# A change to a kernel

A Trainium2 kernel in raw Bass. Each change is traced through the code before it is run; then its result is given, and at the end why.

## The inputs

The reference program's inputs, by name, type and shape:

~~~text
L0_attn_x: float32 [4, 2048, 256]
L0_attn_c_attn_w: float32 [768, 256]
L0_attn_c_attn_b: float32 [768]
L0_attn_q2l_w: float32 [32, 16]
L0_attn_q2l_b: float32 [32]
L0_attn_kv2l_w: float32 [32, 16]
L0_attn_kv2l_b: float32 [32]
L0_attn_l2o_w: float32 [16, 32]
L0_attn_l2o_b: float32 [16]
L0_attn_wqk_w: float32 [32, 32]
L0_attn_wqk_b: float32 [32]
L0_attn_cproj_w: float32 [256, 256]
L0_attn_cproj_b: float32 [256]
L0_ffn_rw1: float32 [256, 1024]
L0_ffn_rb1: float32 [1024]
L0_ffn_rw2: float32 [1024, 8]
L0_ffn_rb2: float32 [8]
L0_ffn_ew1: float32 [8, 256, 1024]
L0_ffn_eb1: float32 [8, 1024]
L0_ffn_ew2: float32 [8, 1024, 256]
L0_ffn_eb2: float32 [8, 256]
~~~

## The kernel

This version passes the check below. Parts that the changes do not touch are left out, as marked.

~~~python
from contextlib import ExitStack
import numpy as np
import concourse.bass as bass
from concourse import mybir
F32 = mybir.dt.float32
F32R = mybir.dt.float32r
BF16 = mybir.dt.bfloat16
U32 = mybir.dt.uint32
ALU = mybir.AluOpType
ACT = mybir.ActivationFunctionType
AX = mybir.AxisListType
P = 128
B, T, C = 4, 2048, 256
N = B * T
H, HD, L = 16, 16, 32
HG = P // L
G = H // HG
CH = 512
NC = T // CH
TT = CH // P
KC = C // P
# ... lines 22 to 34 left out
    def sem(self, name):
        return self.ctx.enter_context(self.nc.semaphore(f"{self.stage}_{name}"))
def project_heads(nc, a, d):
# ... lines 38 to 40 left out
    with ExitStack() as ctx:
        s = Scope(nc, ctx, "proj")
        sb, ps, sem = s.sb, s.ps, s.sem
# ... lines 44 to 82 left out
        consts_in = sem("consts_in")
        filled = sem("filled")
        folded = sem("folded")
# ... lines 86 to 110 left out
        loads = [
# ... lines 112 to 139 left out
        def _(pool):
            def load(chunk, buf):
                pool.dma_start(xt[:, buf], xt_src[chunk]).then_inc(xt_in[buf], 16)
            def low_x(c):
# ... lines 144 to 151 left out
                if more:
                    pool.wait_ge(x_split, chunks(c, 1, 1))
                    load(nxt, buf)
# ... lines 155 to 161 left out
            load(0, 0)
            load(1, 1)
# ... lines 164 to 166 left out
        def _(sp):
            for dst, src in loads:
                sp.dma_start(dst, src).then_inc(consts_in, 16)
# ... lines 170 to 192 left out
        def _(pe):
            pe.wait_ge(consts_in, 16 * len(loads))
# ... lines 195 to 199 left out
            last.then_inc(folded, 1)
            nc.tensor.matmul(fin_q[:, 0:G], fold_q[:], b_cq[:], start=True, stop=True)
            nc.tensor.matmul(fin_q[:, G:2 * G], fold_k[:], b_ck[:], start=True, stop=True)
            nc.tensor.matmul(fin_k[:, 0:P], rot[:, 0], wqk[:], start=True, stop=True).then_inc(folded, 1)
# ... lines 204 to 247 left out
        def _(act):
# ... lines 249 to 274 left out
            act.wait_ge(consts_in, 16 * len(loads))
# ... lines 276 to 281 left out
        def _(dve):
# ... lines 283 to 286 left out
            dve.wait_ge(consts_in, 16 * len(loads))
            dve.wait_ge(folded, 2)
# ... lines 289 to 292 left out
            for high, _, src in split:
                nc.vector.tensor_copy(high, src).then_inc(high_weights, 1)
            nc.vector.tensor_copy(rot_r[:], rot[:, 1]).then_inc(weights_ready, 1)
            for i, (high, low, src) in enumerate(split):
                dve.wait_ge(high_weights, i + 1)
                nc.vector.tensor_tensor(low, src, high.bitcast(F32), ALU.subtract).then_inc(weights_ready, 1)
            nc.vector.tensor_scalar(b_q[:], fin_q[:, 0:G], b_small[:, 0:1], None, ALU.add).then_inc(weights_ready, 1)
            nc.vector.tensor_scalar(b_k[:], fin_q[:, G:2 * G], b_small[:, 1:2], None, ALU.add).then_inc(weights_ready, 1)
            dve.wait_ge(filled, 3)
            dve.wait_ge(weights_ready, WEIGHTS)
            def rope(c):
# ... lines 304 to 307 left out
                for i, (x, bias, table, dst) in enumerate(outs):
# ... lines 309 to 312 left out
                    nc.vector.scalar_tensor_tensor(dst, lat[par][x][:], bias[:, g:g + 1], table[:, at],
                                                   ALU.add, ALU.mult).then_inc(roped, 1)
            def finish(c):
# ... lines 316 to 318 left out
                nc.vector.tensor_tensor(k_full[:, par], fin_k[:], k_cos[:, c[1] % OPS], ALU.add).then_inc(k_full_done, 1)
# ... lines 320 to 326 left out
            def values(c):
                buf = c[1] // G % 2
                for pair in range(2):
                    dve.wait_ge(v_ready, chunks(c, 2, pair + 1))
                    dve.wait_ge(v_out[buf], chunks(c, 16 * G, FREE, bufs=2))
                    for t in range(2):
                        last = nc.vector.tensor_tensor(
                            v_tok[:, buf, 2 * pair + t, :, 0:HD],
                            v_ps[pair][:, t, :].rearrange("p (h e) -> p h e", e=HD),
                            b_v[:].rearrange("p (h e) -> p h e", e=HD), ALU.add)
# ... lines 337 to 350 left out
KS = [(p, c, kt) for p in range(2) for c in range(NC) for kt in range(TT * (c + 1))]
KSG = len(KS) // 2
MU = [(c, j, t, kb) for c in range(NC) for j in range(HG) for t in range(TT) for kb in range(c + 1)]
MUG = len(MU)
PER_STEP = MUG // KSG
LEAD = 5 * HG * TT
CHUNK_END = [TT * (c + 1) * (c + 2) // 2 for c in range(NC)]
MU_END = [HG * TT * (c + 1) * (c + 2) // 2 for c in range(NC)]
def maxima_ending(k):
    done = LEAD + PER_STEP * (k + 1)
# ... lines 361 to 364 left out
def attend(nc, a, d):
    ITS = SLOTS // 2
    NK = len(KS)
    with ExitStack() as ctx:
        s = Scope(nc, ctx, "att")
        sb, ps, sem = s.sb, s.ps, s.sem
# ... lines 371 to 385 left out
        score_ps = [ps(f"score{i}", [P, CH]) for i in range(3)]
# ... lines 387 to 389 left out
        consts_in = sem("consts_in")
# ... lines 391 to 400 left out
        exped = sem("exped")
# ... lines 402 to 411 left out
        loads = [(mask_f[:], a["mask"]), (ident[:], a["ident"])]
# ... lines 413 to 415 left out
        def misc_uses():
            out = []
            for k in range(NK):
# ... lines 419 to 423 left out
            if maxima_ending(NK - 1) is not None:
                out.append(("max", maxima_ending(NK - 1)))
# ... lines 426 to 432 left out
        def max_bank(u):
            return (u - LEAD) % 3
        uses = misc_uses()
        assert len(uses) == MISC_BODY, uses
        def first_of_chunk(k):
            return KS[k][2] == 0
        def chunk_step(k):
            return NC * KS[k][0] + KS[k][1]
        def last_step(n):
            return (n // NC) * KSG + CHUNK_END[n % NC]
        def load(sp, slot, par, c):
            for dst, f in ((q_st[0:L, c], 0), (q_st[L:2 * L, c], 0), (q_st[2 * L:3 * L, c], 1),
                           (k_st[0:L, par, c], 2), (k_st[L:2 * L, par, c], 3), (k_st[2 * L:3 * L, par, c], 2)):
                sp.dma_start(dst.bitcast(F32), qk_src[slot, c, f]).then_inc(loaded[c], 16)
            sp.dma_start(v_st[:, par, c], d["v"][slot, c]).then_inc(loaded[c], 16)
        def put_shift(sp, m):
            for row, src in ((3 * L, max_high), (3 * L + 1, max_low)):
                sp.dma_start(q_st[row:row + 1, m % NC].rearrange("p j (t n) -> p (j t) n", n=P).bitcast(F32),
                             src[:, m % 2].bitcast(F32)).then_inc(shift_in[m % 2], 16)
        @block.sync
        def _(sp):
            for dst, src in loads:
                sp.dma_start(dst, src).then_inc(consts_in, 16)
            for c in range(NC):
                load(sp, 0, 0, c)
# ... lines 458 to 460 left out
            with sp.Fori(0, B) as b, sp.Fori(0, G // 2) as gp:
# ... lines 462 to 464 left out
                for k in range(NK + 1):
                    n = chunk_step(k - 1) if k else None
                    if k and (k == NK or first_of_chunk(k)):
                        sp.wait_ge(weighted, it * NK + k)
                        load(sp, slot[n // NC + 1], (n // NC + 1) % 2, n % NC)
                    m = maxima_ending(k - 1) if k else None
                    if m is not None:
                        sp.wait_ge(max_split, it * (2 * NC) + (m + 1 + FREE))
                        put_shift(sp, m)
                    n = 2 * NC - 1 if k == NK else sums_at(k)
                    if n is not None:
                        sp.wait_ge(y_done, it * (2 * NC) + (n + 1 + FREE))
                        sp.dma_start(d["y"][b, n % NC, :, :, bass.ds(cols[n // NC], HG * HD)],
                                     y[:, n % 2].rearrange("p t j e -> p t (j e)")).then_inc(y_out[n % 2], 16)
            for i in range(2):
                sp.wait_ge(y_out[i], 16 * ITS * NC + FREE)
            for c in range(NC):
                sp.wait_ge(loaded[c], 112 * (SLOTS + 1))
            for i in range(2):
                sp.wait_ge(shift_in[i], 32 * (ITS * NC + 1))
        @block.tensor
        def _(pe):
            def max_unit(base, u, wait_free=True):
                group, r = divmod(u, MUG)
                c, j, t, kb = MU[r]
                par = group % 2
                if r == 0 or MU[r - 1][0] != c:
                    pe.wait_ge(loaded[c], base * (2 * 112) + 112 * (group + 1))
                if wait_free:
                    pe.wait_ge(unit_reduced, base * (2 * MUG) + (u - 1 if (u - LEAD) % (2 * MUG) < 2 else u - 2))
                width = CH if kb < c else (t + 1) * P
                out = max_ps[max_bank(u)]
                last = nc.tensor.matmul(out[:, 0:width], q_st[0:3 * L, c, j, t * P:(t + 1) * P],
                                        k_st[0:3 * L, par, kb, j, 0:width], start=True, stop=(kb < c))
                if kb == c:
                    last = nc.tensor.matmul(out[:, width - P:width], ident_b[:], mask[:], start=False, stop=True)
                last.then_inc(unit_scored, 1)
            def misc_free(it, use):
                before = [what for what, _ in uses[:max(use - MISC_HEAD, 0)]]
                if use:
                    pe.wait_ge(max_split, it * (2 * NC) + ((min(use, MISC_HEAD) + before.count("max")) + FREE))
                if use >= MISC_HEAD:
                    pe.wait_ge(y_done, it * (2 * NC) + (before.count("sum") + FREE))
            def transpose_max(it, m, use):
                pe.wait_ge(max_combined, it * (2 * NC) + (m + 1))
                misc_free(it, use)
                nc.tensor.transpose(misc[0:HG * TT, 0:P], neg_max[:, m % 2], ident[:]).then_inc(misc_ready, 1)
            def turn_sums(it, n, use):
                pe.wait_ge(acc_read, it * (2 * NC) + (n + 1))
                misc_free(it, use)
                for t in range(TT):
                    last = nc.tensor.transpose(misc[:, t * P:(t + 1) * P], y_raw[:, n % 2, t * P:(t + 1) * P], ident[:])
                last.then_inc(misc_ready, 1)
# ... lines 518 to 532 stand in the diff
                p, c, kt = KS[k]
                diag = kt >= TT * c
                pe.wait_ge(exped, exps_through(HG * (k + 1)))
                if diag:
                    before = (NC * p + c) * TT + (kt - TT * c)
                    pe.wait_ge(masked, it * (2 * NC * TT) + (before + 1))
                if kt == 0 and k:
                    pe.wait_ge(acc_read, it * (2 * NC) + (NC * p + c))
                q0 = max(kt - TT * c, 0) * P
                for j in range(HG):
                    last = nc.tensor.matmul(acc[j * L:(j + 1) * L, q0:CH], v_st[:, p, kt // TT, kt % TT, j * L:(j + 1) * L],
                                            probs[:, k % 4, j, q0:CH], start=(kt == 0), stop=(kt == TT * (c + 1) - 1),
                                            skip_group_check=True)
                last.then_inc(weighted, 1)
            pe.wait_ge(consts_in, 16 * len(loads))
            pe.wait_ge(ones_set, 3)
            for u in range(LEAD):
                max_unit(0, u, wait_free=(u >= 2))
# ... lines 551 to 570 stand in the diff
                if maxima_ending(NK - 1) is not None:
                    transpose_max(it, maxima_ending(NK - 1), MISC_HEAD + use)
                    use += 1
                turn_sums(it, 2 * NC - 1, MISC_HEAD + use)
        @block.scalar
        def _(act):
            def read_acc(it, n):
                act.wait_ge(weighted, it * NK + last_step(n))
                act.wait_ge(y_done, it * (2 * NC) + (max(n - 1, 0) + FREE))
                nc.scalar.activation(y_raw[:, n % 2], acc[:], ACT.Copy).then_inc(acc_read, 1)
            with act.Fori(0, ITS) as it:
                for k in range(NK):
                    p, c, kt = KS[k]
                    q0 = max(kt - TT * c, 0) * P
                    if k >= 4:
                        act.wait_ge(weighted, it * NK + (k - 3))
                    for j in range(HG):
                        act.wait_ge(scored, it * (HG * NK) + (HG * k + j + 1))
                        nc.scalar.activation(probs[:, k % 4, j, q0:CH], score_ps[(HG * k + j) % 3][:, q0:CH],
                                             ACT.Exp).then_inc(exped, 1)
                    if k and first_of_chunk(k):
                        read_acc(it, chunk_step(k) - 1)
                read_acc(it, 2 * NC - 1)
        @block.gpsimd
        def _(pool):
            zero = pool.to_reg(0.0)
            with pool.Fori(0, ITS) as it:
                for k in range(NK):
                    p, c, kt = KS[k]
                    if kt < TT * c:
                        continue
                    q0 = (kt - TT * c) * P
                    pool.wait_ge(exped, it * (HG * NK) + HG * (k + 1))
                    pool.sem_inc(edge_due, 1)
                    edge = probs[:, k % 4, :, q0:q0 + P]
                    nc.gpsimd.affine_select(out=edge, in_=edge, pattern=[[0, HG], [1, P]], compare_op=ALU.is_ge,
                                            fill=zero, base=0, channel_multiplier=-1).then_inc(masked, 1)
        @block.vector
        def _(dve):
            nc.vector.memset(k_st[3 * L:3 * L + 2].bitcast(F32), 1.0).then_inc(ones_set, 1)
            dve.wait_ge(consts_in, 16 * len(loads))
            nc.vector.tensor_copy(mask[:], mask_f[:]).then_inc(ones_set, 1)
            nc.vector.tensor_copy(ident_b[:], ident[:]).then_inc(ones_set, 1)
            def reduce_unit(base, u):
                r = u % MUG
                c, j, t, kb = MU[r]
                m = NC * (u // MUG) + c
                width = CH if kb < c else (t + 1) * P
                dve.wait_ge(unit_scored, base * (2 * MUG) + (u + 1))
                nc.vector.tensor_reduce(partial_max[:, m % 2, j * TT + t, kb:kb + 1], max_ps[max_bank(u)][:, 0:width],
                                        AX.X, ALU.max).then_inc(unit_reduced, 1)
            def combine_max(base, m, units):
                dve.wait_ge(unit_reduced, base * (2 * MUG) + units)
# ... lines 624 to 642 left out
            for u in range(LEAD):
# ... lines 644 to 648 left out
            with dve.Fori(0, ITS) as it:
                use = 0
                for k in range(NK):
                    for i in range(PER_STEP):
                        reduce_unit(it, LEAD + PER_STEP * k + i)
# ... lines 654 to 659 left out
                    if maxima_ending(k) is not None:
                        combine_max(it, maxima_ending(k), LEAD + PER_STEP * (k + 1))
                if maxima_ending(NK - 1) is not None:
                    split_max(it, maxima_ending(NK - 1), MISC_HEAD + use)
# ... lines 664 to 666 left out
SUBS = 2
DROPPED = 65536
def mix_and_route(nc, a, d, keep_on_chip):
# ... lines 670 to 673 left out
    with ExitStack() as ctx:
        s = Scope(nc, ctx, "mix")
        sb, ps, sem = s.sb, s.ps, s.sem
# ... lines 677 to 681 left out
        cproj_b = sb("cproj_b", [P, C])
# ... lines 683 to 689 left out
        fold8 = sb("fold8", [P, E])
        before_f = sb("before_f", [P, P])
        before = sb("before", [P, P], BF16)
        ones_b = sb("ones_b", [P, P], BF16)
        rev = sb("rev", [P, E])
        head_map = sb("head_map", [64, 64])
        bias_col = sb("bias_col", [64, P])
        ones = sb("ones", [64, P])
        w_out = sb("w_out", [P, KC, C])
        b_out = sb("b_out", [P, C])
        eps = sb("eps", [P, 1])
        zero_rows = sb("zero_rows", [P, 2048])
        yr = sb("yr", [P, SUBS, TT, C])
        yt = sb("yt", [P, KC, CH])
        xr = sb("xr", [P, SUBS, TT, C])
        xb = sb("xb", [P, SUBS, TT, C])
        z = sb("z", [P, SUBS, TT, C])
        x1 = sb("x1", [P, ROUND, TT, C])
        stats = sb("stats", [P, SUBS, TT, 6])
        moments = sb("moments", [P, SUBS, TT, 2])
        std = sb("std", [P, SUBS, TT])
        rstd = sb("rstd", [P, SUBS, TT])
        shift = sb("shift", [P, SUBS, TT])
        x1t_high = sb("x1t_high", [P, KC, CH], F32R)
        x1t_low = sb("x1t_low", [P, KC, CH], F32R)
        hid = sb("hid", [P, MC, CH])
        l2 = sb("l2", [P, CH])
        logits = sb("logits", [P, TT, E])
        rest = sb("rest", [P, TT, E])
        top = sb("top", [P, 2, TT])
        cand = sb("cand", [P, 2, TT, E])
        rank = sb("rank", [P, 2, TT])
        hot = sb("hot", [P, 2, TT, E])
        hot_b = sb("hot_b", [P, SUBS, TT, E], BF16)
        seen = sb("seen", [P, E])
        seen_add = sb("seen_add", [P, E])
        seen_b = sb("seen_b", [P, SUBS, E], BF16)
        at_pos = sb("at_pos", [P, 2, TT, E])
        pos = sb("pos", [P, 2 * TT])
        fits = sb("fits", [P, 2 * TT])
        slot = sb("slot", [P, 2 * TT])
        off = sb("off", [P, 2 * TT])
        clipped = sb("clipped", [P, 2 * TT])
        scatter_idx = sb("scatter_idx", [P, SUBS, 2 * TT], U32)
        mix_ps = [ps(f"mix{i}", [P, 2, C]) for i in range(2)]
        xt_ps = [ps(f"xt{i}", [P, CH]) for i in range(2)]
# ... lines 736 to 741 stand in the diff
        disp_zeroed = sem("disp_zeroed")
        chunk_in = [sem(f"chunk_in{i}") for i in range(SUBS)]
        biased = sem("biased")
        mixed = sem("mixed")
        z_done = sem("z_done")
        stats_done = sem("stats_done")
        moments_done = sem("moments_done")
        aggr_due = sem("aggr_due")
        std_done = sem("std_done")
        rstd_done = sem("rstd_done")
        norm_ready = sem("norm_ready")
        x1_done = sem("x1_done")
        turned = sem("turned")
        high_done = sem("high_done")
        rw1_split = sem("rw1_split")
        turned_copied = sem("turned_copied")
        x1t_split = sem("x1t_split")
        hid_ready = sem("hid_ready")
        hid_done = sem("hid_done")
        l2_ready = sem("l2_ready")
        l2_copied = sem("l2_copied")
        logits_ready = sem("logits_ready")
        step_done = sem("step_done")
        hot_done = sem("hot_done")
        pos_ready = sem("pos_ready")
        pos_read = sem("pos_read")
        slots_done = sem("slots_done")
        scatter_due = sem("scatter_due")
        scattered = [sem(f"scattered{i}") for i in range(ROUND)]
        rows_free = sem("rows_free")
        x1_out = [sem(f"x1_out{i}") for i in range(ROUND)]
        for free in (z_done, turned_copied, l2_copied, pos_read, *x1_out, hid_ready, logits_ready, x1_done,
                     hid_done, mixed, x1t_split):
            nc.sync.sem_inc(free, FREE)
        nc.sync.sem_inc(rows_free, ROUND)
        block = ctx.enter_context(nc.Block())
        loads = [
            (l2o[:], a["l2o"]), (kv2l[:], a["kv2l"]), (kv2l_b[:], a["kv2l_b"]), (l2o_b[:], a["l2o_b"]),
            (cproj[:], a["cproj_t"].rearrange("(g r) n -> r g n", r=64)), (cproj_b[:], a["cproj_b"]),
            (rw1[:], a["rw1"].rearrange("(k p) n -> p k n", p=P)), (rb1[:], a["rb1"]),
# ... lines 782 to 787 stand in the diff
        x_src = a["x"].rearrange("(i t p) c -> i p t c", p=P, t=TT)
        def after(c, k):
            return c[0], c[1] + k
        def count(c, per, plus=0, bufs=1):
            body, r = c
            return body * (ROUND // bufs * per) + (r // bufs * per + plus)
        def run_steps(engine, step):
            step((0, 0))
            with engine.Fori(0, BODIES) as it:
                for r in range(1, ROUND + 1):
                    step((it, r))
            for c in range(BODIES * ROUND + 1, NCH):
                step((0, c))
        def is_first(c):
            return isinstance(c[0], int) and c[1] == 0
        def is_last(c, ahead):
            return isinstance(c[0], int) and c[1] + ahead >= NCH
        @block.sync
        def _(sp):
            def load(chunk, buf):
                sp.dma_start(yr[:, buf], d["y"].rearrange("b c p t n -> (b c) p t n")[chunk]).then_inc(chunk_in[buf], 16)
                sp.dma_start(xr[:, buf], x_src[chunk]).then_inc(chunk_in[buf], 16)
            def store(c, chunk):
# ... lines 811 to 820 stand in the diff
            sp.wait_ge(turned, KC)
            sp.wait_ge(biased, 1)
            load(2, 0)
            store((0, 0), 0)
            def step(c):
                chunk = {k: c[0] * ROUND + (c[1] + k) for k in (1, 3)}
                if not isinstance(c[0], int):
                    chunk = {k: sp.snap(v) for k, v in chunk.items()}
                if not is_last(c, 3):
                    sp.wait_ge(turned, count(c, 2 * KC, 3 * KC))
                    sp.wait_ge(biased, count(c, 1, 2))
                    load(chunk[3], (c[1] + 3) % SUBS)
                if not is_last(c, 1):
                    store(after(c, 1), chunk[1])
                if not is_first(c):
                    done = after(c, -1)
                    sp.wait_ge(scattered[done[1] % ROUND], count(done, 16 * 2 * TT, 16 * 2 * TT, bufs=ROUND))
                    sp.sem_inc(rows_free, 1)
            run_steps(sp, step)
            for i in range(ROUND):
                sp.wait_ge(x1_out[i], 16 * NCH // ROUND + FREE)
        @block.gpsimd
        def _(pool):
            pool.memset(eps[:], EPS).then_inc(set_up, 1)
            pool.memset(ones[:], 1.0).then_inc(set_up, 1)
            pool.memset(seen[:], 0.0).then_inc(set_up, 1)
# ... lines 847 to 853 stand in the diff
                pool.wait_ge(chunk_in[sub], count(c, 32, 32, bufs=SUBS))
                if c[1] >= SUBS:
                    pool.wait_ge(z_done, count(c, 2, 2 - 2 * SUBS + FREE))
                nc.gpsimd.tensor_tensor(xb[:, sub], xr[:, sub], b_out[:].unsqueeze(1).broadcast_to([P, TT, C]),
                                        ALU.add).then_inc(biased, 1)
            def scatter(c):
                pool.wait_ge(slots_done, count(c, 1, 1))
                pool.sem_inc(scatter_due, 1)
                pool.wait_ge(disp_zeroed, 16 * E)
                for kt in range(2 * TT):
                    pool.indirect_dma_start(
                        d["disp"], bass.IndirectOffsetOnAxis(ap=scatter_idx[:, c[1] % SUBS, kt:kt + 1], axis=0),
                        x1[:, c[1] % ROUND, kt % TT, :], None, bounds_check=last_slot, oob_is_err=False,
                    ).then_inc(scattered[c[1] % ROUND], 16)
            def step(c):
                if not is_first(c):
                    scatter(after(c, -1))
                if not is_last(c, 2):
                    bias(after(c, 2))
            bias((0, 0))
            bias((0, 1))
            run_steps(pool, step)
            scatter((0, NCH - 1))
            for i in range(ROUND):
# ... lines 878 to 884 stand in the diff
            pe.wait_ge(folded, 3)
            for g in range(G):
                half = 64 * (g % 2)
                nc.tensor.matmul(mix_ps[1][half:half + 64, g // 2, :], head_map[:], cproj[:, g], start=True, stop=True)
            for g in range(G):
# ... lines 890 to 895 stand in the diff
                    for t in range(TT):
                        last = nc.tensor.transpose(xt_ps[k][:, t * P:(t + 1) * P], source(t)[:, k * P:(k + 1) * P], ident[:])
                    last.then_inc(turned, 1)
            def turn_x1(c):
                pe.wait_ge(x1_done, count(c, TT, TT + FREE))
                turn(lambda t: x1[:, c[1] % ROUND, t], lambda k: pe.wait_ge(turned_copied, count(c, KC, k + 1 + FREE)))
            def turn_y(c):
                pe.wait_ge(chunk_in[c[1] % SUBS], count(c, 32, 32, bufs=SUBS))
                turn(lambda t: yr[:, c[1] % SUBS, t], lambda k: None if is_first(c) else
                     pe.wait_ge(x1t_split, count(c, KC, k + 1 - KC + FREE)))
            def mix(c):
                pe.wait_ge(turned_copied, count(c, KC, KC + FREE))
                for i in range(2):
                    if not is_first(c):
                        pe.wait_ge(z_done, count(c, 2, i - 1 + FREE))
                    for t in range(2):
                        for k in range(KC):
                            last = nc.tensor.matmul(mix_ps[i][:, t, :], yt[:, k, (2 * i + t) * P:(2 * i + t + 1) * P],
                                                    w_out[:, k], start=(k == 0), stop=(k == KC - 1))
                    last.then_inc(mixed, 1)
            def router(c, m):
                if m == 0:
                    pe.wait_ge(x1t_split, count(c, 2, 2 + FREE))
                if not is_first(c) or m >= 2:
                    pe.wait_ge(hid_done, count(c, MC, m - 1 + FREE))
                terms = [(w, x, k) for k in range(KC) for w, x in ((rw1_high, x1t_high), (rw1_high, x1t_low), (rw1_low, x1t_high))]
                for i, (w, x, k) in enumerate(terms):
                    last = nc.tensor.matmul(hid_ps[m % 2][:], w[:, k, m * P:(m + 1) * P], x[:, k, :],
                                            start=(i == 0), stop=(i == len(terms) - 1))
                last.then_inc(hid_ready, 1)
            def router_out(c):
                pe.wait_ge(hid_done, count(c, MC, MC + FREE))
                pe.wait_ge(l2_copied, count(c, 1, FREE))
                for m in range(MC):
                    j = m % HG
                    last = nc.tensor.matmul(l2_ps[j * L:(j + 1) * L, :], rw2[:, m, :], hid[:, m, :],
                                            start=(m < HG), stop=(m >= HG), skip_group_check=True)
                last.then_inc(l2_ready, 1)
                pe.wait_ge(l2_copied, count(c, 1, 1 + FREE))
                pe.wait_ge(pos_read, count(c, 1, FREE))
                for t in range(TT):
                    last = nc.tensor.matmul(small[:, 0, t, :], l2[:, t * P:(t + 1) * P], fold8[:], start=True, stop=True)
                last.then_inc(logits_ready, 1)
            def positions(c):
                pe.wait_ge(hot_done, count(c, 1, 1))
                for t in range(TT):
                    nc.tensor.matmul(small[:, 1, t, :], before[:], hot_b[:, c[1] % SUBS, t, :], start=True, stop=False)
                    for t0 in range(t):
                        nc.tensor.matmul(small[:, 1, t, :], ones_b[:], hot_b[:, c[1] % SUBS, t0, :], start=False, stop=False)
                    last = nc.tensor.matmul(small[:, 1, t, :], ones_b[:], seen_b[:, c[1] % SUBS, :], start=False, stop=True)
                last.then_inc(pos_ready, 1)
            def step(c):
                ahead = not is_last(c, 1)
                turn_x1(c)
                if ahead:
                    turn_y(after(c, 1))
                for m in range(MC):
                    router(c, m)
                    if m == 1 and ahead:
                        mix(after(c, 1))
                    if m == 1 and not is_first(c):
                        positions(after(c, -1))
                router_out(c)
            turn_y((0, 0))
            mix((0, 0))
            run_steps(pe, step)
            positions((0, NCH - 1))
# ... lines 963 to 969 stand in the diff
                nc.scalar.activation(std[:, c[1] % SUBS], moments[:, c[1] % SUBS, :, 1], ACT.Sqrt,
                                     bias=eps[:]).then_inc(std_done, 1)
            def norm(c, tiles):
                sub, buf = c[1] % SUBS, c[1] % ROUND
                act.wait_ge(norm_ready, count(c, 1, 1))
                act.wait_ge(rows_free, count(c, 1, 1))
                act.wait_ge(x1_out[buf], count(c, 16, FREE, bufs=ROUND))
                for t in tiles:
                    nc.scalar.activation(x1[:, buf, t], z[:, sub, t], ACT.Identity, bias=shift[:, sub, t:t + 1],
                                         scale=rstd[:, sub, t:t + 1]).then_inc(x1_done, 1)
            def copy_y(c):
                for k in range(KC):
                    act.wait_ge(turned, count(c, 2 * KC, k + 1))
                    if not is_first(c):
                        act.wait_ge(mixed, count(c, 2, FREE))
                    nc.scalar.activation(yt[:, k], xt_ps[k][:], ACT.Copy).then_inc(turned_copied, 1)
            def step(c):
                ahead = not is_last(c, 1)
                for k in range(KC):
                    act.wait_ge(turned, count(c, 2 * KC, KC + k + 1))
                    act.wait_ge(hid_ready, count(c, MC, FREE))
                    nc.scalar.activation(x1t_high[:, k], xt_ps[k][:], ACT.Copy).then_inc(high_done, 1)
                if ahead:
                    copy_y(after(c, 1))
                for m in range(MC):
                    act.wait_ge(hid_ready, count(c, MC, m + 1 + FREE))
                    nc.scalar.activation(hid[:, m], hid_ps[m % 2][:], ACT.Relu, bias=rb1[:, m:m + 1]).then_inc(hid_done, 1)
                    if m == 4 and ahead:
                        deviation(after(c, 1))
                    if m >= 5 and ahead:
                        norm(after(c, 1), range(m - 5, TT if m == MC - 1 else m - 4))
                act.wait_ge(l2_ready, count(c, 1, 1))
                act.wait_ge(logits_ready, count(c, 1, FREE))
                nc.scalar.activation(l2[:], l2_ps[:], ACT.Copy).then_inc(l2_copied, 1)
            copy_y((0, 0))
            deviation((0, 0))
            norm((0, 0), range(TT))
            run_steps(act, step)
        @block.vector
# ... lines 1009 to 1022 stand in the diff
                for k in range(KC):
                    dve.wait_ge(high_done, count(c, KC, k + 1))
                    nc.vector.tensor_tensor(x1t_low[:, k], xt_ps[k][:], x1t_high[:, k].bitcast(F32),
                                            ALU.subtract).then_inc(x1t_split, 1)
            def moments_of(c):
                sub = c[1] % SUBS
                for i in range(2):
                    dve.wait_ge(mixed, count(c, 2, i + 1 + FREE))
                    dve.wait_ge(biased, count(c, 1, 1))
                    if c[1] >= SUBS:
                        dve.wait_ge(x1_done, count(c, TT, TT - TT * SUBS + FREE))
                    nc.vector.tensor_tensor(z[:, sub, 2 * i:2 * i + 2], mix_ps[i][:], xb[:, sub, 2 * i:2 * i + 2],
                                            ALU.add).then_inc(z_done, 1)
                for t in range(TT):
                    if t % 2 == 0:
                        dve.wait_ge(z_done, count(c, 2, t // 2 + 1 + FREE))
                    nc.vector.bn_stats(stats[:, sub, t], z[:, sub, t]).then_inc(stats_done, 1)
                for t in range(TT):
                    dve.wait_ge(stats_done, count(c, TT, t + 1))
                    dve.sem_inc(aggr_due, 1)
                    nc.vector.bn_aggr(moments[:, sub, t], stats[:, sub, t]).then_inc(moments_done, 1)
                dve.wait_ge(std_done, count(c, 1, 1))
                nc.vector.reciprocal(rstd[:, sub], std[:, sub]).then_inc(rstd_done, 1)
                dve.wait_ge(rstd_done, count(c, 1, 1))
                nc.vector.scalar_tensor_tensor(shift[:, sub], moments[:, sub, :, 0], -1.0, rstd[:, sub],
                                               ALU.mult, ALU.mult).then_inc(norm_ready, 1)
            STEPS = 22
            def chained(c, first, steps):
                for i, issue in enumerate(steps):
                    issue().then_inc(step_done, 1)
                    dve.wait_ge(step_done, count(c, STEPS, first + i + 1))
                return len(steps)
            rev_b = rev[:].unsqueeze(1).broadcast_to([P, TT, E])
            def wide(ap):
                return ap.unsqueeze(2).broadcast_to([P, TT, E])
            def choose(c):
                dve.wait_ge(logits_ready, count(c, 1, 1 + FREE))
                v = nc.vector
                sub, ci = c[1] % SUBS, c[0] * ROUND + c[1]
                n = chained(c, 0, [lambda: v.tensor_tensor(logits[:], small[:, 0], rb2[:], ALU.add)])
                for k, vals in enumerate((logits, rest)):
                    n += chained(c, n, [
                        lambda: v.tensor_reduce(top[:, k], vals[:], AX.X, ALU.max),
                        lambda: v.tensor_tensor(cand[:, k], vals[:], wide(top[:, k]), ALU.is_equal),
                        lambda: v.tensor_tensor(cand[:, k], cand[:, k], rev_b, ALU.mult),
                        lambda: v.tensor_reduce(rank[:, k], cand[:, k], AX.X, ALU.max),
                        lambda: v.tensor_tensor(hot[:, k], wide(rank[:, k]), rev_b, ALU.is_equal),
                    ])
                    if k == 0:
                        n += chained(c, n, [
                            lambda: v.scalar_tensor_tensor(rest[:], hot[:, 0], -3.0e38, logits[:], ALU.mult, ALU.add)])
# ... lines 1074 to 1076 left out
                nc.vector.tensor_tensor(hot_b[:, sub], hot[:, 0], hot[:, 1], ALU.add).then_inc(hot_done, 1)
                dve.wait_ge(hot_done, count(c, 1, 1))
                n += chained(c, n, [
                    lambda: v.tensor_reduce(seen_add[:], hot_b[:, sub].rearrange("p t e -> p e t"), AX.X, ALU.add),
                    lambda: v.tensor_tensor(seen[:], seen[:], seen_add[:], ALU.add)])
                return n
            def place(c, n):
# ... lines 1084 to 1091 left out
                n += chained(c, n, [
                    lambda: v.tensor_reduce(pos[:], at_pos[:].rearrange("p k t e -> p (k t) e"), AX.X, ALU.add),
                    lambda: v.tensor_scalar(fits[:], pos[:], float(CAP), None, ALU.is_lt),
                    lambda: v.tensor_scalar(off[:], fits[:], -float(DROPPED), float(DROPPED + E * CAP), ALU.mult, ALU.add),
                    lambda: v.scalar_tensor_tensor(slot[:], flat, -float(CAP), pos[:], ALU.mult, ALU.add)])
                dve.wait_ge(rows_free, count(c, 1, ROUND - 1))
                n += chained(c, n, [
                    lambda: v.tensor_tensor(scatter_idx[:, sub], slot[:], off[:], ALU.add),
                    lambda: v.tensor_scalar(clipped[:], pos[:], float(CAP - 1), float(E * CAP), ALU.min, ALU.add)])
                v.tensor_copy(kept[:, ci], fits[:])
                v.scalar_tensor_tensor(gather_idx[:, ci], flat, -float(CAP), clipped[:], ALU.mult, ALU.add).then_inc(slots_done, 1)
# ... lines 1103 to 1114 left out
def experts(nc, a, d):
    ITS = E // SUBS
    HALVES = SUBS * CAP // CH
    with ExitStack() as ctx:
        s = Scope(nc, ctx, "exp")
        sb, ps, sem = s.sb, s.ps, s.sem
# ... lines 1121 to 1136 left out
        xt_ps = [ps(f"xt{i}", [P, CH]) for i in range(KC)]
# ... lines 1138 to 1164 left out
        def _(sp):
            def load_rows(h, q):
                sp.dma_start(rows[:, q], rows_src[h]).then_inc(rows_in[q], 16)
            def load_weights(e, sub):
                for dst, src in ((w1[:, sub], a["ew1"][e].rearrange("(k p) n -> p k n", p=P)),
                                 (w2[:, sub], a["ew2"][e].rearrange("(m p) n -> p m n", p=P))):
                    sp.dma_start(dst, src).then_inc(w_in[sub], 16)
            def load_biases(e, sub):
                for dst, src in ((b1[:, sub], a["eb1"][e]), (b2[:, sub], a["eb2"][e])):
                    sp.dma_start(dst, src).then_inc(b_in[sub], 16)
# ... lines 1175 to 1200 left out
        def _(pe):
            pe.wait_ge(ident_in, 16)
            def turn(it, q):
                pe.wait_ge(rows_in[q % HALVES], it * 16 + 16 * (q // HALVES + 1))
                for k in range(KC):
                    pe.wait_ge(turned_copied, it * (KC * HALVES) + ((KC * q + max(k - 1, 0) if q or k else 0) + FREE))
                    for t in range(TT):
                        last = nc.tensor.transpose(xt_ps[k][:, t * P:(t + 1) * P], rows[:, q % HALVES, t, k * P:(k + 1) * P], ident[:])
# ... lines 1209 to 1244 left out
        def _(act):
# ... lines 1246 to 1251 left out
            def rows_of(it, q):
                for k in range(KC):
                    act.wait_ge(turned, it * (KC * HALVES) + (KC * q + k + 1))
                    act.wait_ge(hid_ready, it * (MC * HALVES) + (max(MC * (q - 1), 0) + FREE))
                    nc.scalar.activation(rows_high[:, q % 2, k], xt_ps[k][:], ACT.Copy).then_inc(rows_high_done, 1)
# ... lines 1257 to 1274 left out
        def _(dve):
# ... lines 1276 to 1280 left out
            def rows_of(it, q):
                for k in range(KC):
                    dve.wait_ge(rows_high_done, it * (KC * HALVES) + (KC * q + k + 1))
                    nc.vector.tensor_tensor(rows_low[:, q % 2, k], xt_ps[k][:], rows_high[:, q % 2, k].bitcast(F32),
                                            ALU.subtract).then_inc(turned_copied, 1)
            def add_bias(it, q):
# ... lines 1287 to 1289 left out
                for i in range(2):
                    dve.wait_ge(eo_ready, it * (2 * HALVES) + (2 * q + i + 1 + FREE))
                    nc.vector.tensor_tensor(eo[:, q % 2, 2 * i:2 * i + 2], eo_ps[i][:],
                                            b2[:, q // 2].unsqueeze(1).broadcast_to([P, 2, C]), ALU.add).then_inc(eo_done, 1)
# ... lines 1294 to 1307 left out
def combine(nc, a, d, keep_on_chip, out):
# ... lines 1309 to 1311 left out
    with ExitStack() as ctx:
        s = Scope(nc, ctx, "fin")
        sb, sem = s.sb, s.sem
# ... lines 1315 to 1353 left out
        def _(pool):
            pool.memset(eps[:], EPS).then_inc(set_up, 1)
            for ci in range(NCH):
                if ci >= SUBS:
                    pool.wait_ge(z_done, TT * (ci - 1))
                for kt in range(2 * TT):
                    pool.indirect_dma_start(
                        eo[:, ci % SUBS, kt, :], None, d["eo"],
                        bass.IndirectOffsetOnAxis(ap=gather_idx[:, ci, kt:kt + 1], axis=0),
                    ).then_inc(gathered[ci % SUBS], 16)
        @block.sync
        def _(sp):
            def load(ci, sub):
                sp.dma_start(x1[:, sub].rearrange("p t c -> p (t c)"), d["x1"][ci]).then_inc(x1_in[sub], 16)
            def body(it, ci, ahead):
                for sub in range(SUBS):
                    if ahead is not None:
                        sp.wait_ge(half_done, it * (SUBS * TT) + TT * (sub + 1))
                        load(ahead[sub], sub)
                    sp.wait_ge(result_done, it * (SUBS * TT) + (TT * (sub + 1) + FREE))
                    sp.dma_start(out_dst[ci[sub]], result[:, sub]).then_inc(stored[sub], 16)
            for sub in range(SUBS):
                load(sub, sub)
# ... lines 1377 to 1396 left out
        def _(dve):
# ... lines 1398 to 1400 left out
            nc.vector.tensor_scalar(total[:], ratio[:], 1.0, None, ALU.add).then_inc(weights, 1)
# ... lines 1402 to 1409 left out
            with dve.Fori(0, ITS) as it:
                for sub in range(SUBS):
# ... lines 1412 to 1416 left out
                    for t in range(TT):
                        nc.vector.scalar_tensor_tensor(half_z[:, sub, t], eo[:, sub, t], w_here[:, sub, t:t + 1], x1[:, sub, t],
                                                       ALU.mult, ALU.add).then_inc(half_done, 1)
                    for t in range(TT):
                        dve.wait_ge(half_done, it * (SUBS * TT) + (TT * sub + t + 1))
                        nc.vector.scalar_tensor_tensor(z[:, sub, t], eo[:, sub, TT + t], w_here[:, sub, TT + t:TT + t + 1],
                                                       half_z[:, sub, t], ALU.mult, ALU.add).then_inc(z_done, 1)
# ... lines 1424 to 1453 left out
def laid_out(w):
# ... lines 1455 to 1460 left out
    return {
# ... lines 1462 to 1477 left out
        "cproj_b": np.tile(w["L0_attn_cproj_b"], (P, 1)),
# ... lines 1479 to 1519 left out
~~~

## The check

Each version is built for the chip and then run in the instruction-level simulator with its race detector on. The run must end, and the outputs must be finite and agree with the reference within bounds. A version can fail by a data race, a semaphore race, a deadlock, NaN or inf, wrong values, a read of memory that it has not written, or a refusal by the build. The simulator fills memory that was never written with NaN and refuses most reads of bytes that still belong to an earlier tile.

## Change 1, to the kernel above

~~~diff
--- before.py
+++ after.py
@@ -518,15 +518,15 @@
             def exps_through(h):
                 return exps_next + (h - HG * NK)
             def score(it, k, j):
-                p, c, kt = KS[k]
-                n = NC * p + c
+                p, c, kt = KS[k % NK]
+                n = NC * p + c + 2 * NC * (k // NK)
                 h = HG * k + j
                 if kt == 0 and j == 0:
                     pe.wait_ge(shift_in[n % 2], it * (32 * NC) + 32 * (n // 2 + 1))
                 if h >= 3:
-                    pe.wait_ge(exped, exps_through(h - 2))
+                    pe.wait_ge(exped, exps_through(h - 1 if k == NK and j < 2 else h - 2))
                 q0 = max(kt - TT * c, 0) * P
-                nc.tensor.matmul(score_ps[h % 3][:, q0:CH],
+                nc.tensor.matmul(score_ps[h % (HG * NK) % 3][:, q0:CH],
                                  k_st[:, p, kt // TT, j, (kt % TT) * P:(kt % TT + 1) * P],
                                  q_st[:, c, j, q0:CH], start=True, stop=True).then_inc(scored, 1)
             def weigh(it, k):
@@ -551,20 +551,25 @@
                 if u + 1 in MU_END:
                     m = MU_END.index(u + 1)
                     transpose_max(0, m, m)
+            for j in range(HG - 1):
+                score(0, 0, j)
             with pe.Fori(0, ITS) as it:
                 use = 0
                 exps_next = pe.snap((it + 1) * (HG * NK))
-                for j in range(HG):
-                    score(it, 0, j)
+                score(it, 0, HG - 1)
                 for k in range(NK):
                     for j in range(HG):
-                        if k + 1 < NK:
+                        if k < NK - 1 or j < HG - 1:
                             score(it, k + 1, j)
-                        max_unit(it, LEAD + PER_STEP * k + j)
+                        if k < NK - 1:
+                            max_unit(it, LEAD + PER_STEP * k + j)
                     if k and maxima_ending(k - 1) is not None:
                         transpose_max(it, maxima_ending(k - 1), MISC_HEAD + use)
                         use += 1
                     weigh(it, k)
+                    if k == NK - 1:
+                        for j in range(HG):
+                            max_unit(it, LEAD + PER_STEP * k + j)
                     if sums_at(k) is not None:
                         turn_sums(it, sums_at(k), MISC_HEAD + use)
                         use += 1
@@ -736,6 +741,7 @@
         hid_ps = [ps(f"hid{i}", [P, CH]) for i in range(2)]
         l2_ps = ps("l2", [P, CH])
         small = ps("small", [P, 2, TT, E])
+        fold_in = sem("fold_in")
         consts_in = sem("consts_in")
         set_up = sem("set_up")
         folded = sem("folded")
@@ -782,6 +788,7 @@
             (rw2[:, :, 0:E], a["rw2"].rearrange("(m p) n -> p m n", p=P)), (rb2[:], a["rb2"]), (ident[:], a["ident"]),
             (fold8[:], a["fold8"]), (before_f[:], a["before"]), (rev[:], a["rev"]),
         ]
+        FOLD_LOADS = 6
         SET_UP = 7
         FOLDED = 8
         disp_rows = d["disp"].rearrange("(i p r) c -> i p (r c)", p=P, r=8)
@@ -811,10 +818,12 @@
                 sp.wait_ge(x1_done, count(c, TT, TT + FREE))
                 buf = c[1] % ROUND
                 sp.dma_start(d["x1"][chunk], x1[:, buf].rearrange("p t c -> p (t c)")).then_inc(x1_out[buf], 16)
-            for c in range(SUBS):
-                load(c, c)
-            for dst, src in loads:
+            for dst, src in loads[:FOLD_LOADS]:
+                sp.dma_start(dst, src).then_inc(fold_in, 16)
+            load(0, 0)
+            for dst, src in loads[FOLD_LOADS:]:
                 sp.dma_start(dst, src).then_inc(consts_in, 16)
+            load(1, 1)
             sp.wait_ge(set_up, SET_UP)
             for i in range(E):
                 sp.dma_start(disp_rows[i], zero_rows[:]).then_inc(disp_zeroed, 16)
@@ -847,7 +856,7 @@
             pool.memset(seen_b[:], 0.0).then_inc(set_up, 1)
             pool.memset(zero_rows[:], 0.0).then_inc(set_up, 1)
             pool.memset(ones_b[:], 1.0).then_inc(set_up, 1)
-            pool.wait_ge(folded, FOLDED)
+            pool.wait_ge(folded, FOLDED - 2)
             last_slot = pool.to_reg(E * CAP - 1)
             def bias(c):
                 sub = c[1] % SUBS
@@ -878,7 +887,7 @@
                 pool.wait_ge(scattered[i], 16 * 2 * TT * NCH // ROUND)
         @block.tensor
         def _(pe):
-            pe.wait_ge(consts_in, 16 * len(loads))
+            pe.wait_ge(fold_in, 16 * FOLD_LOADS)
             pe.wait_ge(set_up, SET_UP)
             nc.tensor.matmul(mix_ps[0][0:64, 0, 0:64], l2o[:], kv2l[:], start=True, stop=True)
             nc.tensor.matmul(mix_ps[0][0:64, 0, 64:65], l2o[:], kv2l_b[:], start=True, stop=True).then_inc(folded, 1)
@@ -890,6 +899,7 @@
                 last = nc.tensor.matmul(xt_ps[0][:, 0:C], bias_col[:], cproj[:, g], start=(g == 0), stop=(g == G - 1))
             last.then_inc(folded, 1)
             pe.wait_ge(folded, FOLDED)
+            pe.wait_ge(consts_in, 16 * (len(loads) - FOLD_LOADS))
             def turn(source, wait_free):
                 for k in range(KC):
                     wait_free(k)
@@ -963,7 +973,7 @@
         @block.scalar
         def _(act):
             act.wait_ge(set_up, SET_UP)
-            act.wait_ge(consts_in, 16 * len(loads))
+            act.wait_ge(consts_in, 16 * (len(loads) - FOLD_LOADS))
             nc.scalar.activation(rw1_high[:], rw1[:], ACT.Copy).then_inc(rw1_split, 1)
             def deviation(c):
                 act.wait_ge(moments_done, count(c, TT, TT))
@@ -1009,14 +1019,15 @@
         def _(dve):
             nc.vector.memset(rw2[:, :, E:L], 0.0).then_inc(set_up, 1)
             dve.wait_ge(set_up, SET_UP)
-            dve.wait_ge(consts_in, 16 * len(loads))
+            dve.wait_ge(fold_in, 16 * FOLD_LOADS)
             dve.wait_ge(folded, 1)
             nc.vector.tensor_copy(head_map[:], mix_ps[0][0:64, 0, 0:64]).then_inc(folded, 1)
             nc.vector.tensor_scalar(bias_col[:], ones[:], mix_ps[0][0:64, 0, 64:65], l2o_b[:], ALU.mult, ALU.add).then_inc(folded, 1)
             dve.wait_ge(folded, 4)
             nc.vector.tensor_copy(w_out[:], mix_ps[1][:]).then_inc(folded, 1)
+            nc.vector.tensor_tensor(b_out[:], xt_ps[0][:, 0:C], cproj_b[:], ALU.add).then_inc(folded, 1)
+            dve.wait_ge(consts_in, 16 * (len(loads) - FOLD_LOADS))
             nc.vector.tensor_copy(before[:], before_f[:]).then_inc(folded, 1)
-            nc.vector.tensor_tensor(b_out[:], xt_ps[0][:, 0:C], cproj_b[:], ALU.add).then_inc(folded, 1)
             dve.wait_ge(rw1_split, 1)
             nc.vector.tensor_tensor(rw1_low[:], rw1[:], rw1_high[:].bitcast(F32), ALU.subtract).then_inc(folded, 1)
             def split_x1(c):
~~~

### Trace

1. Hunks in order.
 - `score`: indices wrap with `k % NK`; `n` gains `2 * NC * (k // NK)`; the `exped` wait changes for `k == NK`; the bank becomes `h % (HG * NK) % 3`. Touches `score_ps`, `q_st`, `k_st`, `shift_in`, `exped`, `scored`.
 - PE loop: three scores of step 0 precede the loop, the fourth opens the body, and three scores of the next pass are issued at k = NK-1. The four `max_unit` calls of k = NK-1 move behind `weigh`.
 - Mix semaphores: new `fold_in`, `FOLD_LOADS = 6`.
 - SP of mix: six fold loads, `load(0, 0)`, other constants, `load(1, 1)`.
 - Pool waits `folded` at `FOLDED - 2`.
 - PE, ACT, DVE: constant waits split; the `b_out` add moves ahead of the `before` copy.

2. Constants. HG = 4, NC = 4, TT = 4, NK = 80, KSG = 40, MUG = 160, PER_STEP = 4, LEAD = 80. `CHUNK_END` = 4, 12, 24, 40; `MU_END` = 16, 48, 96, 160.

3. Are scores counted correctly? Before the loop: 3. Each pass: 1 at the top, 4 × 79 for k = 0..78, 3 at k = 79, total 320. Score (it, 0, 0) is therefore number it·320 + 1, which is ACT's `it * (HG * NK) + (HG * k + j + 1)`. Three surplus scores remain after the last pass; no printed line waits on them. The final `turn_sums` follows them on PE, and the Trainium skill's TensorE page says matmuls complete in program order, so whatever follows `misc_ready` follows them too.

4. Is a score bank rewritten while ACT still reads it? In a pass, h = 317, 318, 319 use banks 2, 0, 1. The wrapped scores j = 0, 1, 2 use banks 0, 1, 2, so the counts needed are 319, 320 and 318.
 - j = 0: h = 320, wait h-1 = 319.
 - j = 1: h = 321, wait 320.
 - j = 2: h = 322, wait h-2 = 320, stronger than needed.
 - j = 3 in the next pass: h = 3, bank 0, wait it·320 + 1, after exp 0 of that pass.
 - A middle h = 100 waits 98, the exp of h = 97, same bank.
`exps_through(h - 1 if k == NK and j < 2 else h - 2)` closes this.

5. Is `exps_next` unset in the pre-loop scores? h = 0, 1, 2 fails `if h >= 3`, so the name is not evaluated. In the body it is snapped before `score(it, 0, HG - 1)`.

6. Is the shift row present? At k = 80, n = 8 and the wait is `shift_in[0]` ≥ it·128 + 160. Even maxima: m = 0 from the prologue, then ends at unit counts 96 (m = 2, k = 3), 176 (m = 4, k = 23), 256 (m = 6, k = 43), 336 (m = 8, k = 63). That gives 1 + 4 puts, 160. SP puts m = 8 at its k = 64, well before step 79, and PE transposes it at k = 64. The old wait, (it+1)·128 + 32, is the same number. On the last pass SP's closing wait `32 * (ITS * NC + 1)` equals it, so the put exists.

7. Are q and k of the next slot loaded when the wrapped score reads them? `q_st[..., 0]` and `k_st[..., 0, 0]` are loaded at SP k = 44, after `weighted` 44. PE already waited on `loaded[0]` for unit 320 at k = 60 (base it·224 + 336). Before the loop, unit 0 waits on `loaded[0]` and `ones_set` 3 covers the ones rows. The next overwrite of chunk 0 comes at SP k = 4 of the following pass, behind `weighted` of its fourth step, which PE issues after these scores. Nothing is unordered.

8. Moved max units: does SP overwrite their operands? Units 396..399 now follow `weigh(79)`, whose `weighted` lets SP k = 80 load chunk n = 7: `q_st[:, 3]` and `k_st[:, 0, 3]`. Their r is 76..79, between 48 and 96, so c = 2 and kb ≤ 2. They read `q_st` chunk 2 and `k_st` par 0, chunks 0..2. Disjoint from chunk 3. Chunk 2 is next loaded in the following pass.

9. Can attend lock up? At k = 79 PE waits for exps 319 and 320 before `weigh(79)`. ACT's k = 79 exps need scores issued at PE k = 78 and `weighted` 76, issued earlier. `read_acc(it, 7)` comes after those exps. `weigh(79)` needs exps and the Pool mask, also driven by exps. DVE begins k = 79 with `reduce_unit`, and `maxima_ending(78)` and `(79)` are None, since 396 and 400 are not ends. DVE's lines 654 to 659 are left out; the printed order on PE before step 79 is unchanged. No cycle is found.

10. Do the six fold loads hold all that folding reads? They are `l2o`, `kv2l`, `kv2l_b`, `l2o_b`, `cproj`, `cproj_b`. PE uses `l2o`, `kv2l`, `kv2l_b`, `cproj`; DVE uses `l2o_b`, `cproj_b`. `ones` comes from Pool under `set_up`: six Pool memsets plus one by DVE make 7. `head_map` and `bias_col` come from DVE under `folded` 3. Every read of the six fold loads is covered by 96 on `fold_in`.

11. Are the other constants awaited? `before_f` and `rw1` follow DVE's `consts_in` wait; `rw1_high` follows ACT's and `rw1_split`. `rb2` and `rev` are used later on DVE. PE's `ident`, `rw2`, `fold8` follow its new `consts_in` wait, placed before `turn_y`. ACT's `rb1` is covered, and ACT reads no fold load in the printed lines. Each threshold is 16·(len−6), exactly the increments `loads[FOLD_LOADS:]` makes, so none waits forever.

12. Does `folded` 6 mean `b_out`? Increments: PE 1; DVE `head_map`, `bias_col` reach 3; PE's `last` reaches 4; after `dve.wait_ge(folded, 4)` come `w_out` 5, `b_out` 6, `before` 7, `rw1_low` 8. Waits order the first four ahead of the rest; the rest are on VectorE, whose queue the Trainium skill's PSUM page calls strict FIFO. So 6 names `b_out`, and Pool's `bias` needs just that plus `xr`, awaited by `chunk_in`. In the old order 6 would have been `before`; the swap is what makes it right.

13. PSUM and operands in the moved add: `xt_ps[0]` is its one PSUM input and `cproj_b` its SBUF one. PE rewrites `xt_ps[0]` only after `folded` 8. Pool touches no PSUM.

14. SP order: neither `load(0, 0)` nor `load(1, 1)` needs a wait, and readers wait for 32 on their own `chunk_in`. `load(2, 0)` keeps its waits on `turned` and `biased`.

15. Weighing. No printed line gives a fault. The riskiest new access is the wrapped score overwriting banks 0 and 1 across the loop edge, closed by the `h - 1` threshold; next is Pool's early read of `b_out`, closed by the swapped increments. Leftover risk: surplus `scored` increments and unseen DVE lines. The forecast is that the version passes.

Verdict before the run: it passes the check (chance of passing: 90 in 100).

### Result

The version passed the check.

## Why change 1 passed

A near version deadlocked:

~~~text
DeadlockException: Deadlock detected!
simulate(): machine quiescent with 7 timeline(s) still parked — deadlock:
  The program has branches, so an instruction said to be still to come may never run.
  Core 0: PE is stuck at I-7399 (Matmult, kernel.py:529): att_exped (Sem141) is 2560 and must be >= 2561. Everything found on this core that adds to it has run; ACT I-8955 (Activation, kernel.py:594) is the last in program order.
[cut]
~~~

From that version to this one:

~~~diff
--- before.py
+++ after.py
@@ -518,5 +518,5 @@
             def exps_through(h):
                 return exps_next + (h - HG * NK)
-            def score(it, k, j, exps_through=exps_through):
+            def score(it, k, j):
                 p, c, kt = KS[k % NK]
                 n = NC * p + c + 2 * NC * (k // NK)
@@ -552,9 +552,10 @@
                     m = MU_END.index(u + 1)
                     transpose_max(0, m, m)
-            for j in range(HG):
-                score(0, 0, j, exps_through=lambda h: h)
+            for j in range(HG - 1):
+                score(0, 0, j)
             with pe.Fori(0, ITS) as it:
                 use = 0
                 exps_next = pe.snap((it + 1) * (HG * NK))
+                score(it, 0, HG - 1)
                 for k in range(NK):
                     for j in range(HG):
@@ -577,5 +578,4 @@
                     use += 1
                 turn_sums(it, 2 * NC - 1, MISC_HEAD + use)
-                score(it, NK, HG - 1)
         @block.scalar
         def _(act):
~~~

The likeliest break is at the loop edge: a score hoisted out of its own pass must not wait for an exp that only a later pass produces. ACT adds 320 to `exped` per pass, and the message's total of 2560 implies eight passes.

The near version ended the body with `score(it, NK, HG - 1)`. There h = 323, so `exps_through(h - 2)` asks for (it + 1)·320 + 1. After an earlier pass, ACT's next pass supplies that exp. After the last it asks for 2561, and ACT has finished, as the message says: "att_exped (Sem141) is 2560 and must be >= 2561".

In the passing version that fourth score opens the next body as `score(it, 0, HG - 1)`. With h = 3 it waits for it·320 + 1, which ACT reaches within the same pass. At k = NK - 1, `if k < NK - 1 or j < HG - 1` leaves three wrapped scores, with thresholds it·320 + 319, 320 and 320. All are reachable in the last pass, and they cover the bank needs of 319, 320 and 318. The `h - 1` case supplies the first two; `h - 2` would give only 318 and 319, freeing the banks one exp early (not run).

The rule comes from the code's counts and the message.

On a chip. No chip run of this version is shown, and a pass in the simulator leaves that open.

The trace in hindsight. Step 4 decided it: its thresholds for h = 320, 321, 322 recount to 319, 320, 320, and the fourth score falls in the next body with it·320 + 1. Steps 3 and 9 add that the three surplus scores are harmless and that the exps awaited at k = 79 are already fed. No step said outright that the eighth pass has no successor, which is what stopped the near version; the final weighing named bank reuse instead. Step 9 rested partly on left-out DVE lines, as it said, and step 6 on `maxima_ending`, whose end is not printed. The pass settles both doubts for the simulator: neither the surplus `scored` increments nor the unseen DVE lines break this version.

To carry over. When a software pipeline hoists next-pass work into a loop body, evaluate each hoisted wait on the final pass against the total its producer will ever add. Then check separately that the threshold still covers the last reader of the reused bank.
